# A change to a kernel

A Trainium2 kernel in raw Bass. Each change is traced through the code before it is run; then its result is given, and at the end why.

## The inputs

From the reference program:

~~~python
kernel_name = 'mk_cond_seq_d2_seqx_r8_9f6b7b'
~~~

The reference program's inputs, by name, type and shape:

~~~text
x: float32 [128, 32, 128]
cond_1024: float32 [128, 128]
L0_cond_Wqkv: float32 [128, 384]
L0_cond_bqkv: float32 [384]
L0_cond_Wproj: float32 [128, 128]
L0_cond_bproj: float32 [128]
L0_cond_W1: float32 [128, 512]
L0_cond_b1: float32 [512]
L0_cond_W2: float32 [512, 128]
L0_cond_b2: float32 [128]
L0_cond_Wt: float32 [128, 768]
L0_cond_bt: float32 [768]
L0_cond_g1: float32 [128]
L0_cond_be1: float32 [128]
L0_cond_g2: float32 [128]
L0_cond_be2: float32 [128]
L1_cond_norm1_w: float32 [128]
L1_cond_film1_w: float32 [128, 256]
L1_cond_film1_b: float32 [256]
L1_cond_q_w: float32 [128, 128]
L1_cond_q_b: float32 [128]
L1_cond_k_w: float32 [128, 128]
L1_cond_k_b: float32 [128]
L1_cond_v_w: float32 [128, 128]
L1_cond_v_b: float32 [128]
L1_cond_proj_w: float32 [128, 128]
L1_cond_proj_b: float32 [128]
L1_cond_norm2_w: float32 [128]
L1_cond_film2_w: float32 [128, 256]
L1_cond_film2_b: float32 [256]
L1_cond_mlp_w1: float32 [128, 512]
L1_cond_mlp_b1: float32 [512]
L1_cond_mlp_w2: float32 [512, 128]
L1_cond_mlp_b2: float32 [128]
~~~

## The kernel

This version passes the check below. Parts that the changes do not touch are left out, as marked.

~~~python
from contextlib import ExitStack
import concourse.bass as bass
from concourse import mybir
F32 = mybir.dt.float32
ALU = mybir.AluOpType
ACT = mybir.ActivationFunctionType
AX_X = mybir.AxisListType.X
P = 128
D = 128
NB = 128
L = 32
H, HD = 16, 8
FF = 512
NC = FF // P
TB = P // L
NT = NB * L // P
TG = 4
NG = NT // TG
GB = TG * TB
GN = TG * P
HQ = 4
VW = HD + 1
OW = H * VW
SCALE0 = HD ** -0.5
SCALE1 = D ** -0.5
W_NAMES = [("Wt", 6 * D), ("film1", 2 * D), ("film2", 2 * D), ("Wproj", D), ("v1", D), ("proj1", D),
           ("Wqkv", 3 * D), ("W1_0", FF), ("W2_0", FF), ("q1", D), ("k1", D), ("W1_1", FF), ("W2_1", FF)]
W_AT, W_ALL = {}, 0
# ... lines 29 to 31 left out
C_NAMES = [("bt", 6), ("g1", 1), ("be1", 1), ("g2", 1), ("be2", 1), ("bq", 1), ("bk", 1), ("bv", 1), ("b1_0", NC),
           ("n1", 1), ("n2", 1), ("f1b", 2), ("f2b", 2), ("q1b", 1), ("k1b", 1), ("v1b", 1), ("b1_1", NC)]
C_AT, C_ALL = {}, 0
# ... lines 35 to 37 left out
R_NAMES = ["gate0", "gate1", "bproj0", "b2_0", "bproj1", "b2_1"]
def build(nc, x, cond, weights, columns, rows, out):
    with ExitStack() as ctx:
        def sb(name, shape):
            return ctx.enter_context(nc.sbuf_tensor(name, shape, F32))
        def sem(name):
            return ctx.enter_context(nc.semaphore(name))
        gates_d = nc.dram_tensor("gates_scratch", [TB, 2, NT, D], F32, kind="Internal").ap()
        values_d = nc.dram_tensor("values_scratch", [2, GN, OW], F32, kind="Internal").ap()
        X = sb("X", [P, NT, D])
        gate = sb("gate", [P, 2, NT, D])
        W = sb("W", [P, W_ALL])
# ... lines 50 to 53 left out
        A, B = sb("A", [D, 4 * NB]), sb("B", [D, 4 * NB])
# ... lines 55 to 73 left out
        PT = sb("PT", [P, TG, GN])
# ... lines 75 to 79 left out
        bank = [ctx.enter_context(nc.psum_tensor(f"bank{i}", [P, 512], F32)) for i in range(8)]
# ... lines 81 to 94 left out
        gb_ready, xg_ready, y_ready, y_used, x_updated = (
            sem(n) for n in ("gb_ready", "xg_ready", "y_ready", "y_used", "x_updated"))
# ... lines 97 to 105 left out
        rden_ready, o_used, ot_ready, ot_moved = (sem(n) for n in ("rden_ready", "o_used", "ot_ready", "ot_moved"))
        qkv1_ready, qk1_moved, v1_moved, s1_ready, max1_ready, s1_used, p1_ready, den1_ready, rden1_ready, p1_scaled, pt1_ready, ssq_ready = (
            sem(n) for n in ("qkv1_ready", "qk1_moved", "v1_moved", "s1_ready", "max1_ready", "s1_used", "p1_ready", "den1_ready",
                             "rden1_ready", "p1_scaled", "pt1_ready", "ssq_ready"))
        u_ready, g_ready = sem("u_ready"), sem("g_ready")
        out_done = sem("out_done")
        def w(name, i=0, n=D):
            at = W_AT[name][0] + i * n
            return W[:, at:at + n]
        def c(name, i=0):
            at = C_AT[name][0] + i
            return col[:, at:at + 1]
        def r(name):
            return row[:, R_NAMES.index(name), :]
        def by_tile(ap):
            return ap.rearrange("p (t d) -> p t d", t=TG)
        def by_seq(ap):
            return ap.rearrange("p (b t) -> p b t", t=L)
        def over_keys(ap):
            return ap.unsqueeze(2).broadcast_to([P, TG, L])
        def wait(eng, s, n):
            if not isinstance(n, int) or n > 0:
                eng.wait_ge(s, n)
        def group_steps(eng, step, first=1, turns=3):
            for g in range(first):
                step(g, g % 2)
            with eng.Fori(0, turns) as i:
                step(i * 2 + first, first % 2)
                step(i * 2 + first + 1, (first + 1) % 2)
            for g in range(first + 2 * turns, NG):
                step(g, g % 2)
        def known(g, low, high):
            return not isinstance(g, int) or low <= g < high
        def x_group(gg):
            if isinstance(gg, int):
                g = gg % NG
                return slice(g * TG, (g + 1) * TG)
            return bass.ds(((gg) % NG) * TG, TG)
        def x_tile(gg, t):
            if isinstance(gg, int):
                return slice((gg % NG) * TG + t, (gg % NG) * TG + t + 1)
            return bass.ds((gg % NG) * TG + t, 1)
        def seqs(gg):
            if isinstance(gg, int):
                return slice(gg * GB, (gg + 1) * GB)
            return bass.ds(gg * GB, GB)
        def one(gg):
            return slice(gg, gg + 1) if isinstance(gg, int) else bass.ds(gg, 1)
# ... lines 154 to 165 left out
            def spread_q(g, p):
                wait(sp, s_ready, 4 * g - 4)
                sp.wait_ge(qkv_moved, 2 * g + 1)
                for a in range(HQ):
                    sp.dma_start(Qx[L * a:L * (a + 1), p, :, a, :], by_seq(Qs[L * a:L * (a + 1), p, :])).then_inc(q_spread[p], 16)
            def spread_v(g, p, k):
                sp.wait_ge(qkv_moved, 2 * g + 2)
                wait(sp, pv_done, 4 * g - 4)
                sp.dma_start(values_d[p].rearrange("(t x) w -> x t w", x=P),
                             Vs[:, p, :].rearrange("p (t w) -> p t w", t=TG)).then_inc(v_stored[p], 16)
                sp.wait_ge(v_stored[p], 16 * (k + 1))
                src = values_d[p].rearrange("(b l) (a w) -> a l b w", l=L, a=HQ)
                for a in range(HQ):
                    sp.dma_start(Vx[L * a:L * (a + 1), p, :, a, :], src[a]).then_inc(v_spread[p], 16)
# ... lines 180 to 188 left out
            def spread_gates(n, i, tiles):
                for b in range(TB):
                    sp.dma_start(gate[L * b:L * (b + 1), i, tiles, :].rearrange("p t d -> p (t d)"),
                                 gates_d[b:b + 1, i, tiles, :].rearrange("o t d -> o (t d)")
                                 .broadcast_to([L, (tiles.stop - tiles.start) * D])).then_inc(gates_in[n], 16)
# ... lines 194 to 215 left out
        def _(pool):
# ... lines 217 to 221 left out
            def power(gg, p, skipped=0):
                pool.wait_ge(v_ready, gg + 1)
                wait(pool, xhat_ready, gg - 1)
                pool.tensor_tensor(rstd[:, p, :], v_sb[:, p, :], minus_half[:, :], ALU.pow).then_inc(pool_chain, 1)
                pool.wait_ge(pool_chain, gg + 2 - skipped)
                pool.tensor_tensor(shift[:, p, :], mk[:, p, :], rstd[:, p, :], ALU.mult).then_inc(rstd_ready, 1)
            def add_shift(gg, p, phase=0, g=-1):
                pool.wait_ge(hA_ready, gg + 1)
                if phase == 0:
                    wait(pool, qkv_ready, 3 * (g + 1))
                elif phase == 2:
                    pool.wait_ge(qkv1_ready, 3 * (g + 1))
                else:
                    pool.wait_ge(u_ready, NC * ((phase // 2) * NG + g + 1))
                pool.tensor_tensor(by_seq(h[:, p, :]), by_seq(hA[:, p, :]),
                                   B[:, seqs(gg)].unsqueeze(2).broadcast_to([P, GB, L]), ALU.add).then_inc(h_ready, 1)
            def subtract_max(g, t):
                tile = 4 * g + t
                pool.wait_ge(smax_ready, tile + 1)
                pool.tensor_tensor(by_seq(Ss[:, 1, :]), by_seq(Sc[:, :]),
                                   smax[:, 1, :].unsqueeze(2).broadcast_to([P, TB * HQ, L]),
                                   ALU.subtract).then_inc(s_used[1], 1)
# ... lines 244 to 256 left out
            def add_gated(phase, g, p):
                gg = phase * NG + g
                pool.wait_ge(y_used, gg + 2)
                at = x_group(g) if isinstance(g, int) else bass.ds((gg + NG) % NG * TG, TG)
                pool.tensor_tensor(X[:, at, :], by_tile(yG[:, :]), by_tile(xg[:, p, :]), ALU.add).then_inc(x_updated, 1)
# ... lines 262 to 272 left out
            def attention0(g, p):
                add_shift(g + 2, p, 0, g)
                if known(g, 1, NG):
                    if p == 0:
                        pool.wait_ge(gates_in[1], 16 * TB)
# ... lines 278 to 280 left out
                first = isinstance(g, int) and g == 0
                if not first:
                    add_gated(0, g - 1, 1 - p)
                if known(g, 0, NG - 1):
                    subtract_max(g + 1, 1)
                if first:
# ... lines 287 to 291 left out
            def scale_rows(gg, p):
                pool.wait_ge(rstd_ready, gg + 1)
                if isinstance(gg, int) and gg == 2 * NG + 3:
                    pool.wait_ge(hT_ready, gg)
                else:
                    pool.wait_ge(hT_ready, gg - 1)
                at = x_group(gg % NG) if isinstance(gg, int) else bass.ds(gg % NG * TG, TG)
                pool.tensor_tensor(by_tile(xhat[:, p, :]), X[:, at, :],
                                   rstd[:, p, :].unsqueeze(2).broadcast_to([P, TG, D]), ALU.mult).then_inc(xhat_ready, 1)
            def power1(gg, p):
                pool.wait_ge(v_ready, gg + 1)
                wait(pool, xhat_ready, gg - 1)
                pool.tensor_tensor(rstd[:, p, :], v_sb[:, p, :], minus_half[:, :], ALU.pow).then_inc(rstd_ready, 1)
            def attention1(g, p):
                if isinstance(g, int) and g == 0:
                    pool.wait_ge(xg_ready, 2 * NG)
                    add_gated(1, 7, 1)
                power1(2 * NG + g + 3, 1 - p)
                scale_rows(2 * NG + g + 3, 1 - p)
                add_shift(2 * NG + g + 2, p, 2, g)
                keep(2, g, p)
            def mlp(phase):
                def step(g, p):
                    gg = phase * NG + g
                    first = isinstance(g, int) and g == 0
                    if phase == 1 and first:
                        power(gg + 3, 1 - p)
                        pool.wait_ge(gates_in[2], 16 * TB)
                        keep(1, 0, 0)
                        add_gated(0, 7, 1)
                        add_shift(gg + 2, p, phase, g)
                        return
                    if phase == 1 or known(g, 0, 6):
                        add_shift(gg + 2, p, phase, g)
                    if phase == 1:
                        power(gg + 3, 1 - p)
                    elif known(g, 0, 5):
                        power(gg + 3, 1 - p, NG)
                    if phase == 1:
                        add_gated(1, g - 1, 1 - p)
                    keep(phase, g, p)
                return step
# ... lines 334 to 338 left out
        def _(dve):
            links = [0]
            def link(ins):
                links[0] += 1
                ins.then_inc(dve_pre, 1)
                dve.wait_ge(dve_pre, links[0])
# ... lines 345 to 354 left out
            def row_stats(gg, tiles=range(TG)):
                for t in tiles:
                    last = dve.bn_stats(stats[:, t, :], X[:, x_tile(gg, t), :])
                if tiles[-1] == TG - 1:
                    last.then_inc(stats_done, 1)
# ... lines 360 to 375 left out
            def modulate(gg, p, stats_of=None):
                if stats_of is not None:
                    dve.wait_ge(stats_done, stats_of + 1)
                dve.wait_ge(hT_ready, gg + 1)
                wait(dve, h_ready, gg - 1)
                dve.tensor_tensor(by_seq(hA[:, p, :]), by_seq(hT_ps[:, :]),
                                  A[:, seqs(gg)].unsqueeze(2).broadcast_to([P, GB, L]), ALU.mult).then_inc(hA_ready, 1)
            def update(phase, g, p):
                gg = phase * NG + g
                dve.wait_ge(y_ready, gg + 1)
                if phase < 2:
                    dve.wait_ge(x_updated, gg + 1)
                    dve.tensor_tensor(by_tile(yG[:, :]), by_tile(y_ps[:, :]), gate[:, phase, x_group(g), :],
                                      ALU.mult).then_inc(y_used, 1)
                else:
                    dve.wait_ge(xg_ready, gg + 1)
                    dve.tensor_tensor(X[:, x_group(g), :], by_tile(y_ps[:, :]), by_tile(xg[:, p, :]),
                                      ALU.add).then_inc(x_updated, 1)
            def row_max(g, t):
                if t % 2 == 0:
                    dve.wait_ge(s_ready, 4 * g + t + 1)
                    S = bank[4]
                else:
                    dve.wait_ge(s_copied, 2 * g + t // 2 + 1)
                    S = Sc
                dve.tensor_reduce(smax[:, t % 2, :], by_seq(S[:, :]), AX_X, ALU.max).then_inc(smax_ready, 1)
            def subtract_max(g, t):
                dve.wait_ge(smax_ready, 4 * g + t + 1)
                dve.tensor_tensor(by_seq(Ss[:, 0, :]), by_seq(bank[4][:, :]),
                                  smax[:, 0, :].unsqueeze(2).broadcast_to([P, TB * HQ, L]),
                                  ALU.subtract).then_inc(s_used[0], 1)
            def turn(g, t):
                dve.wait_ge(s_used[t % 2], 2 * g + t // 2 + 1)
                wait(dve, pt_ready, 4 * g + t - 1)
                dve.transpose(St[:, t % 2, :], Ss[:, t % 2, :]).then_inc(st_ready, 1)
            def o_bank(half):
                return bank[6 + half][:, 0:2 * OW].rearrange("p (n w) -> p n w", w=VW)
            def invert_sums(g, half):
                dve.wait_ge(pv_done, 4 * g + 2 * half + 2)
                dve.reciprocal(rden[:, half, :].unsqueeze(2), o_bank(half)[:, :, HD:VW]).then_inc(rden_ready, 1)
            def normalise(g, p, half):
                dve.wait_ge(rden_ready, 2 * g + half + 1)
                dve.tensor_tensor(On[:, p, 2 * P * half:2 * P * (half + 1)].rearrange("p (n d) -> p n d", d=HD),
                                  o_bank(half)[:, :, 0:HD], rden[:, half, :].unsqueeze(2).broadcast_to([P, 2 * H, HD]),
                                  ALU.mult).then_inc(o_used, 1)
            def softmax1(g, p):
                dve.wait_ge(s1_ready, g + 1)
                dve.tensor_reduce(max1[:, :], by_seq(bank[7][:, 0:P]), AX_X, ALU.max).then_inc(max1_ready, 1)
                dve.wait_ge(max1_ready, g + 1)
                dve.tensor_tensor(by_seq(Ss[:, p, 0:P]), by_seq(bank[7][:, 0:P]), over_keys(max1[:, :]),
                                  ALU.subtract).then_inc(s1_used, 1)
            def normalise1(g, p):
                dve.wait_ge(p1_ready, g + 1)
                dve.tensor_reduce(den1[:, :], by_seq(St[:, p, 0:P]), AX_X, ALU.add).then_inc(den1_ready, 1)
                dve.wait_ge(den1_ready, g + 1)
                dve.reciprocal(rden1[:, :], den1[:, :]).then_inc(rden1_ready, 1)
                dve.wait_ge(rden1_ready, g + 1)
                dve.tensor_tensor(by_seq(St[:, p, P:2 * P]), by_seq(St[:, p, 0:P]), over_keys(rden1[:, :]),
                                  ALU.mult).then_inc(p1_scaled, 1)
                dve.wait_ge(p1_scaled, g + 1)
                if known(g, 2, NG):
                    dve.wait_ge(y_ready, 2 * NG + g - 1)
                dve.transpose(PT[:, p, 0:P], St[:, p, P:2 * P]).then_inc(pt1_ready, 1)
            def move_v1(g, p):
                dve.wait_ge(qkv1_ready, 3 * g + 3)
                if known(g, 2, NG):
                    dve.wait_ge(y_ready, 2 * NG + g - 1)
                dve.tensor_copy(Vs[:, p, 0:GN], bank[4][:, :]).then_inc(v1_moved, 1)
            def mean_square(gg, p):
                dve.wait_ge(ssq_ready, gg - 2 * NG - 2)
                wait(dve, rstd_ready, gg - 1)
                dve.tensor_scalar(v_sb[:, p, :], ssq[:, p, :], 1.0 / D, 1e-6, ALU.mult, ALU.add).then_inc(v_ready, 1)
            def first_stats(gg):
                dve.wait_ge(x_in[gg], 16)
                row_stats(gg)
                dve.wait_ge(stats_done, gg + 1)
                aggregate(gg, gg % 2, True)
            dve.wait_ge(condT_ready, 1)
            dve.tensor_copy(cT[:, :], bank[1][:, 0:NB]).then_inc(ct_ready, 1)
            first_stats(0)
            dve.wait_ge(exp_c, 1)
            link(dve.tensor_scalar(sT[:, :], eT[:, :], 1.0, None, ALU.add))
            link(dve.reciprocal(eT[:, :], sT[:, :]))
            dve.tensor_tensor(sT[:, :], cT[:, :], eT[:, :], ALU.mult).then_inc(y_used, 1)
            dve.wait_ge(col_in, 16)
            for n, (name, i) in enumerate((("bt", 1), ("bt", 4), ("f1b", 0), ("f2b", 0))):
                dve.tensor_scalar(one_plus[:, n:n + 1], c(name, i), 1.0, None, ALU.add)
            link(dve.tensor_scalar(q_bias[:, :], c("bq"), SCALE0, None, ALU.mult))
            dve.wait_ge(x_in[1], 16)
            row_stats(1)
            def film0(phase, g_, be, sh):
                dve.wait_ge(film_ready, phase + 1)
                at = slice(phase * NB, (phase + 1) * NB)
                scale_ps = bank[6][:, (2 * phase + 1) * NB:(2 * phase + 2) * NB]
                shift_ps = bank[6][:, 2 * phase * NB:(2 * phase + 1) * NB]
                link(dve.tensor_scalar(t_mul[:, :], scale_ps, one_plus[:, phase:phase + 1], c(be), ALU.add, ALU.mult))
                dve.tensor_scalar(A[:, at], scale_ps, one_plus[:, phase:phase + 1], c(g_), ALU.add, ALU.mult)
                dve.scalar_tensor_tensor(out=B[:, at], in0=shift_ps, scalar=c("bt", sh), in1=t_mul[:, :],
                                         op0=ALU.add, op1=ALU.add).then_inc(ab_ready, 1)
            film0(0, "g1", "be1", 0)
            dve.tensor_scalar(k_bias[:, :], r_mask[:, :], c("bk"), None, ALU.mult).then_inc(bias_ready, 1)
            dve.wait_ge(ab_ready, 1)
            modulate(0, 0)
            dve.wait_ge(stats_done, 2)
            aggregate(1, 1, True)
            dve.wait_ge(row_in, 16)
            dve.wait_ge(film_ready, 2)
            dve.tensor_tensor(gate_b[:, 0:D], bank[4][:, 0:D], r("gate0"), ALU.add)
            dve.tensor_tensor(gate_b[:, D:2 * D], bank[4][:, D:2 * D], r("gate1"), ALU.add).then_inc(gate_ready, 1)
            film0(1, "g2", "be2", 3)
            dve.tensor_copy(bcol[:, 0, :], c("bv").broadcast_to([D, D]))
            dve.tensor_copy(bcol[:, 1, :], c("v1b").broadcast_to([D, D]))
            dve.wait_ge(fold_ready, 1)
            dve.tensor_copy(vT[:, :], bank[5][:, 0:D]).then_inc(fold_copied, 1)
            dve.wait_ge(zeros_ready, 1)
            dve.wait_ge(qkv_ready, 1)
            for a in range(HQ):
                at = slice(L * a, L * (a + 1))
                last = dve.tensor_scalar(Qx[at, 0, :, a, :], by_seq(bank[2][at, :]), SCALE0, q_bias[at, :], ALU.mult, ALU.add)
            last.then_inc(q0_placed, 1)
            modulate(1, 1)
            first_stats(2)
            dve.wait_ge(fold_ready, 2)
            dve.tensor_copy(wvp[:, :], bank[5][:, D:2 * D])
            dve.tensor_tensor(r("bproj0"), bank[5][:, 2 * D:3 * D], r("bproj0"), ALU.add)
            dve.tensor_tensor(r("bproj1"), bank[5][:, 3 * D:4 * D], r("bproj1"), ALU.add).then_inc(rows_ready, 1)
            row_max(0, 0)
            subtract_max(0, 0)
            turn(0, 0)
            dve.wait_ge(film_ready, 3)
            for phase, (n_, f) in ((2, ("n1", "f1b")), (3, ("n2", "f2b"))):
                at = slice(phase * NB, (phase + 1) * NB)
                scale_ps = bank[7][:, (2 * phase - 4) * NB:(2 * phase - 3) * NB]
                shift_ps = bank[7][:, (2 * phase - 3) * NB:(2 * phase - 2) * NB]
                dve.tensor_scalar(A[:, at], scale_ps, one_plus[:, phase:phase + 1], c(n_), ALU.add, ALU.mult)
                last = dve.tensor_scalar(B[:, at], shift_ps, c(f, 1), None, ALU.add)
            last.then_inc(ab_ready, 1)
            row_max(0, 1)
            dve.wait_ge(x_in[3], 16)
            dve.wait_ge(x_in[4], 16)
            def attention0(g, p):
                first = isinstance(g, int) and g == 0
                modulate(g + 2, p)
                if not first:
                    invert_sums(g - 1, 1)
                turn(g, 1)
                row_max(g, 2)
                if not first:
                    normalise(g - 1, 1 - p, 1)
                subtract_max(g, 2)
                row_stats(g + 3)
                turn(g, 2)
                dve.wait_ge(stats_done, g + 4)
                row_max(g, 3)
                aggregate(g + 3, 1 - p, True)
                invert_sums(g, 0)
                turn(g, 3)
                if known(g, 0, NG - 1):
                    row_max(g + 1, 0)
                normalise(g, p, 0)
                if known(g, 0, NG - 1):
                    subtract_max(g + 1, 0)
                if not first:
                    if p == 0:
                        dve.wait_ge(gates_in[1], 16 * TB)
                    update(0, g - 1, 1 - p)
                if known(g, 0, NG - 1):
                    turn(g + 1, 0)
                    row_max(g + 1, 1)
                if first:
                    dve.wait_ge(gates_in[0], 16 * TB)
            def mlp(phase):
                def step(g, p):
                    gg = phase * NG + g
                    skipped = 0 if phase == 1 else NG
                    if isinstance(g, int) and g == 0:
                        if phase == 1:
                            invert_sums(7, 1)
                            normalise(7, 1, 1)
                        else:
                            softmax1(7, 1)
                            normalise1(7, 1)
                            update(2, 6, 0)
                    first = isinstance(g, int) and g == 0
                    if phase < 3 or known(g, 0, 5):
                        row_stats(gg + 3)
                    if first and phase == 1:
                        dve.wait_ge(stats_done, gg + 4)
                        aggregate(gg + 3, 1)
                        update(0, 7, 1)
                        dve.wait_ge(gates_in[2], 16 * TB)
                        modulate(gg + 2, p)
                    elif phase < 3 or known(g, 0, 5):
                        modulate(gg + 2, p, gg + 3 - skipped)
                        aggregate(gg + 3, 1 - p, False, skipped)
                    elif g < 6:
                        modulate(gg + 2, p)
                    if first and phase == 3:
                        update(2, 7, 1)
                    elif not first:
                        update(phase, g - 1, 1 - p)
                return step
            def attention1(g, p):
                first = isinstance(g, int) and g == 0
                if not first:
                    softmax1(g - 1, 1 - p)
                    normalise1(g - 1, 1 - p)
                move_v1(g, p)
                if first:
                    mean_square(2 * NG + g + 3, 1 - p)
                    update(1, 7, 1)
                modulate(2 * NG + g + 2, p)
                if not first:
                    mean_square(2 * NG + g + 3, 1 - p)
                if known(g, 2, NG):
                    update(2, g - 2, p)
            group_steps(dve, attention0)
            group_steps(dve, mlp(1))
            group_steps(dve, attention1, first=2)
            group_steps(dve, mlp(3), turns=2)
            dve.wait_ge(xg_ready, 4 * NG)
            for half in range(2):
                dve.wait_ge(y_ready, 4 * NG + half)
                lo, hi = 2 * half, 2 * half + 2
                dve.tensor_tensor(X[:, NT - TG + lo:NT - TG + hi, :], by_tile(bank[6 + half][:, :])[:, lo:hi, :],
                                  by_tile(xg[:, 1, :])[:, lo:hi, :], ALU.add).then_inc(x_updated, 1)
        @block.scalar
        def _(act):
            act.dma_start(col[:, :], columns).then_inc(col_in, 16)
            lo, hi = W_AT["Wproj"][0], W_AT["W1_0"][0]
            act.dma_start(W[:, lo:hi], weights[:, lo:hi]).then_inc(wrest_in, 16)
            act.wait_ge(consts_ready, 1)
            act.activation(warm[:, :], minus_half[:, 0:1], ACT.Exp)
            act.wait_ge(ct_ready, 1)
            act.activation(eT[:, :], cT[:, :], ACT.Exp, scale=-1.0).then_inc(exp_c, 1)
            act.dma_start(row[:, :, :], rows.unsqueeze(0).broadcast_to([P, len(R_NAMES), D])).then_inc(row_in, 16)
            def apply(gg, p):
                act.wait_ge(rstd_ready, gg + 1)
                if isinstance(gg, int) and gg == 3 * NG + 3:
                    act.wait_ge(hT_ready, gg)
                else:
                    wait(act, hT_ready, gg - 1)
                for t in range(TG):
                    last = act.activation(xhat[:, p, P * t:P * (t + 1)], X[:, x_tile(gg, t), :], ACT.Identity,
                                          bias=shift[:, p, t:t + 1], scale=rstd[:, p, t:t + 1])
                last.then_inc(xhat_ready, 1)
            def move_q(g, p, k):
                act.wait_ge(qkv_ready, 3 * g + 1)
                wait(act, q_spread[p], 16 * HQ * k)
                act.activation(Qs[:, p, :], bank[2][:, :], ACT.Identity, bias=q_bias[:, :], scale=SCALE0).then_inc(qkv_moved, 1)
            def move_k(g, p, copies=range(HQ)):
                act.wait_ge(qkv_ready, 3 * g + 2)
                wait(act, s_ready, 4 * g - 4)
                for q in copies:
                    last = act.activation(Kx[:, p, q, :], bank[3][:, :], ACT.Identity, bias=k_bias[:, q:q + 1],
                                          scale=r_mask[:, q:q + 1])
                    last.then_inc(kx_ready, 1)
            def move_v(g, p, k):
                act.wait_ge(qkv_ready, 3 * g + 3)
                wait(act, v_stored[p], 16 * k)
                vs = Vs[:, p, :].rearrange("p (n w) -> p n w", w=VW)
                act.activation(vs[:, :, 0:HD], bank[2][:, :].rearrange("p (n d) -> p n d", d=HD),
                               ACT.Copy).then_inc(qkv_moved, 1)
            def exps(g, t):
                tile = 4 * g + t
                act.wait_ge(st_ready, tile + 1)
                wait(act, pv_done, tile - 3)
                act.activation(PT[:, t, :], St[:, t % 2, :], ACT.Exp).then_inc(pt_ready, 1)
            def copy_scores(g, t):
                act.wait_ge(s_ready, 4 * g + t + 1)
                wait(act, s_used[1], 2 * g + t // 2)
                act.activation(Sc[:, :], bank[5][:, :], ACT.Copy).then_inc(s_copied, 1)
            def move_o(g, p):
                act.wait_ge(ot_ready, g + 1)
                act.activation(OTs[:, p, :], bank[1][:, :], ACT.Copy).then_inc(ot_moved, 1)
            def gelus(m, p, chunks=range(NC)):
                for n in chunks:
                    act.wait_ge(u_ready, NC * m + n + 1)
                    bias = c("b1_0" if m_layer[0] == 0 else "b1_1", n)
                    act.activation(gT[:, p, n, :], bank[2 + n][:, :], ACT.Gelu, bias=bias).then_inc(g_ready, 1)
            m_layer = [0]
            apply(0, 0)
            act.wait_ge(bias_ready, 1)
            act.dma_start(W[:, hi:], weights[:, hi:]).then_inc(wmlp_in, 16)
            apply(1, 1)
            act.wait_ge(qkv_ready, 2)
            vs = Vs[:, 0, :].rearrange("p (n w) -> p n w", w=VW)
            for half in range(2):
                act.activation(vs[:, 2 * H * half:2 * H * (half + 1), 0:HD],
                               bank[1][:, 2 * P * half:2 * P * (half + 1)].rearrange("p (n d) -> p n d", d=HD),
                               ACT.Copy).then_inc(qkv_moved, 1)
            act.wait_ge(qkv_ready, 3)
            move_k(0, 0)
            apply(2, 0)
            exps(0, 0)
            copy_scores(0, 1)
            move_q(1, 1, 0)
            def attention0(g, p, k):
                first = isinstance(g, int) and g == 0
                if known(g, 0, NG - 1):
                    move_k(g + 1, 1 - p, (0, 1))
                exps(g, 1)
                copy_scores(g, 3)
                if known(g, 0, NG - 1):
                    move_k(g + 1, 1 - p, (2, 3))
                if known(g, 0, NG - 1):
                    move_v(g + 1, 1 - p, k if p == 0 else k + 1)
                if not first:
                    move_o(g - 1, 1 - p)
                exps(g, 2)
                exps(g, 3)
                if known(g, 0, NG - 1):
                    apply(g + 3, 1 - p)
                if known(g, 0, NG - 1):
                    copy_scores(g + 1, 1)
                    exps(g + 1, 0)
                if known(g, 0, NG - 2):
                    move_q(g + 2, p, k if p == 0 else k + 1)
            attention0(0, 0, 0)
            with act.Fori(0, 2) as i:
                attention0(i * 2 + 1, 1, i)
                attention0(i * 2 + 2, 0, i + 1)
            for g in range(5, NG):
                attention0(g, g % 2, g // 2)
            def mlp(phase):
                def step(g, p):
                    m_layer[0] = phase // 2
                    m = (phase // 2) * NG + g
                    first = isinstance(g, int) and g == 0
                    if first and phase == 3:
                        exps1(7, 1)
                    gelus(m, p, (0, 1))
                    if first and phase == 1:
                        move_o(7, 1)
                    gelus(m, p, (2, 3))
                    if first and phase == 1:
                        apply(NG + 2, 0)
                    if phase < 3 or not isinstance(g, int) or g < 5:
                        apply(phase * NG + g + 3, 1 - p)
                return step
            def exps1(g, p):
                act.wait_ge(s1_used, g + 1)
                if known(g, 2, NG):
                    act.wait_ge(pt1_ready, g - 1)
                act.activation(St[:, p, 0:P], Ss[:, p, 0:P], ACT.Exp, scale=SCALE1).then_inc(p1_ready, 1)
            def sum_squares(gg, p, tiles):
                if tiles[0] == 0:
                    act.wait_ge(x_updated, gg - NG + 2)
                    act.wait_ge(v_ready, gg - 1)
                for t in tiles:
                    last = act.activation(squares[:, t, :], X[:, x_tile(gg, t), :], ACT.Square, accum_out=ssq[:, p, t:t + 1])
                if tiles[-1] == TG - 1:
                    last.then_inc(ssq_ready, 1)
            def move_qk1(g, p, which):
                act.wait_ge(qkv1_ready, 3 * g + which + 1)
                if which == 0:
                    act.activation(Qs[:, p, :], bank[2][:, :], ACT.Identity, bias=c("q1b")).then_inc(qk1_moved, 1)
                else:
                    act.activation(Kx[:, p, 0, :], bank[3][:, :], ACT.Identity, bias=c("k1b")).then_inc(qk1_moved, 1)
            def attention1(g, p):
                first = isinstance(g, int) and g == 0
                if not first:
                    exps1(g - 1, 1 - p)
                sum_squares(2 * NG + g + 3, 1 - p, (0, 1))
                move_qk1(g, p, 0)
                move_qk1(g, p, 1)
                sum_squares(2 * NG + g + 3, 1 - p, (2, 3))
            group_steps(act, mlp(1))
            group_steps(act, attention1, first=2)
            group_steps(act, mlp(3), turns=2)
        @block.tensor
        def _(pe):
            pe.wait_ge(consts_ready, 1)
            pe.wait_ge(cond_in, 16)
            pe.transpose(bank[1][:, 0:NB], c_tok[:, :], ident[:, :]).then_inc(condT_ready, 1)
            def rows_T(gg, p):
                pe.wait_ge(xhat_ready, gg + 1)
                wait(pe, hA_ready, gg)
                for t in range(TG):
                    last = pe.transpose(hT_ps[:, P * t:P * (t + 1)], xhat[:, p, P * t:P * (t + 1)], ident[:, :])
                last.then_inc(hT_ready, 1)
            pe.wait_ge(y_used, 1)
            pe.wait_ge(wt_in, 16)
            for n, i in enumerate((0, 1)):
                last = pe.matmul(bank[6][:, n * NB:(n + 1) * NB], w("Wt", i), sT[:, :], start=True, stop=True)
            last.then_inc(film_ready, 1)
            rows_T(0, 0)
            pe.wait_ge(ab_ready, 1)
            for n, i in enumerate((3, 4)):
                pe.matmul(bank[6][:, (n + 2) * NB:(n + 3) * NB], w("Wt", i), sT[:, :], start=True, stop=True)
            for n, i in enumerate((2, 5)):
                last = pe.matmul(bank[4][:, n * D:(n + 1) * D], sT[:, :], w("Wt", i), start=True, stop=True)
            last.then_inc(film_ready, 1)
            pe.wait_ge(wrest_in, 16)
            pe.transpose(bank[5][:, 0:D], w("v1"), ident[:, :]).then_inc(fold_ready, 1)
            def up(phase, g, p, chunks=range(NC)):
                m = (phase // 2) * NG + g
                pe.wait_ge(h_ready, phase * NG + g + 1)
                for n in chunks:
                    wait(pe, g_ready, NC * (m - 1) + n + 1)
                    last = pe.matmul(bank[2 + n][:, :], w(f"W1_{phase // 2}", n), h[:, p, :], start=True, stop=True)
                    last.then_inc(u_ready, 1)
            def queries0(g, p):
                pe.wait_ge(h_ready, g + 1)
                wait(pe, qkv_moved, 2 * g)
                pe.matmul(bank[2][:, :], w("Wqkv", 0), h[:, p, :], start=True, stop=True).then_inc(qkv_ready, 1)
            def keys0(g, p):
                wait(pe, kx_ready, HQ * g)
                pe.matmul(bank[3][:, :], w("Wqkv", 1), h[:, p, :], start=True, stop=True).then_inc(qkv_ready, 1)
            def values0(g, p):
                pe.wait_ge(qkv_moved, 2 * g + 1)
                for t in range(TG):
                    last = pe.matmul(bank[2][:, P * t:P * (t + 1)], h[:, p, P * t:P * (t + 1)], w("Wqkv", 2),
                                     start=True, stop=True)
                last.then_inc(qkv_ready, 1)
            def scores0(g, p, t):
                tile = 4 * g + t
                if t % 2 == 0:
                    wait(pe, s_used[0], 2 * g + t // 2)
                else:
                    wait(pe, s_copied, 2 * g + t // 2)
                for b in range(TB):
                    at = P * t + L * b
                    last = pe.matmul(bank[4 + t % 2][:, P * b:P * (b + 1)], Qx[:, p, TB * t + b, :, :].rearrange("p a t -> p (a t)"), Kx[:, p, :, at:at + L],
                                     start=True, stop=True)
                last.then_inc(s_ready, 1)
            def weigh0(g, p, t):
                tile = 4 * g + t
                pe.wait_ge(pt_ready, tile + 1)
                if t % 2 == 0:
                    wait(pe, o_used, 2 * g - 1 + t // 2)
                for q in range(HQ):
                    for b in range(TB):
                        at = (t % 2) * OW + q * HQ * VW
                        last = pe.matmul(bank[6 + t // 2][L * b:L * (b + 1), at:at + HQ * VW],
                                         PT[:, t, P * b + L * q:P * b + L * (q + 1)],
                                         Vx[:, p, TB * t + b, :, VW * q:VW * (q + 1)], start=True, stop=True)
                last.then_inc(pv_done, 1)
            def output_T(g, p):
                pe.wait_ge(o_used, 2 * g + 2)
                pe.wait_ge(y_used, g + 1)
                for t in range(TG):
                    last = pe.transpose(bank[1][:, P * t:P * (t + 1)], On[:, p, P * t:P * (t + 1)], ident[:, :])
                last.then_inc(ot_ready, 1)
            def project0(g, p):
                pe.wait_ge(ot_moved, g + 1)
                for t in range(TG):
                    last = pe.matmul(y_ps[:, P * t:P * (t + 1)], OTs[:, p, P * t:P * (t + 1)], w("Wproj"),
                                     start=True, stop=True)
                last.then_inc(y_ready, 1)
            queries0(0, 0)
            for t in range(TG):
                last = pe.matmul(bank[1][:, P * t:P * (t + 1)], h[:, 0, P * t:P * (t + 1)], w("Wqkv", 2), start=True, stop=True)
            last.then_inc(qkv_ready, 1)
            keys0(0, 0)
            rows_T(1, 1)
            for m, name in enumerate(("film1", "film2")):
                for n in range(2):
                    last = pe.matmul(bank[7][:, (2 * m + n) * NB:(2 * m + n + 1) * NB], w(name, n), cT[:, :], start=True, stop=True)
            last.then_inc(film_ready, 1)
            pe.wait_ge(fold_copied, 1)
            pe.matmul(bank[5][:, D:2 * D], vT[:, :], w("proj1"), start=True, stop=True)
            pe.matmul(bank[5][:, 2 * D:3 * D], bcol[:, 0, :], w("Wproj"), start=True, stop=True)
            pe.matmul(bank[5][:, 3 * D:4 * D], bcol[:, 1, :], w("proj1"), start=True, stop=True).then_inc(fold_ready, 1)
            pe.wait_ge(q0_placed, 1)
            pe.wait_ge(kx_ready, HQ)
            scores0(0, 0, 0)
            queries0(1, 1)
            pe.wait_ge(rows_ready, 1)
            scores0(0, 0, 1)
            def attention0(g, p, k):
                first = isinstance(g, int) and g == 0
                rows_T(g + 2, p)
                scores0(g, p, 2)
                if known(g, 0, NG - 1):
                    keys0(g + 1, 1 - p)
                else:
                    pe.wait_ge(wmlp_in, 16)
                    pe.wait_ge(qkv_moved, 2 * NG)
                    up(1, 0, 0, (0, 1))
                pe.wait_ge(v_spread[p], 16 * HQ * (k + 1))
                weigh0(g, p, 0)
                scores0(g, p, 3)
                if known(g, 0, NG - 1):
                    values0(g + 1, 1 - p)
                if not first:
                    output_T(g - 1, 1 - p)
                weigh0(g, p, 1)
                if known(g, 0, NG - 1):
                    pe.wait_ge(q_spread[1 - p], 16 * HQ * (k + 1))
                    pe.wait_ge(kx_ready, HQ * (g + 2))
                    scores0(g + 1, 1 - p, 0)
                if not known(g, 0, NG - 1):
                    pe.wait_ge(s_copied, 2 * NG)
                    pe.wait_ge(s_used[0], 2 * NG)
                    up(1, 0, 0, (2, 3))
                if not first:
                    project0(g - 1, 1 - p)
                if known(g, 0, NG - 1):
                    scores0(g + 1, 1 - p, 1)
                if known(g, 0, NG - 2):
                    queries0(g + 2, p)
                weigh0(g, p, 2)
                weigh0(g, p, 3)
            attention0(0, 0, 0)
            with pe.Fori(0, 2) as i:
                attention0(i * 2 + 1, 1, i)
                attention0(i * 2 + 2, 0, i + 1)
            for g in range(5, NG):
                attention0(g, g % 2, g // 2)
            def down(phase, g, p, y=(y_ps, y_ps)):
                gg, m = phase * NG + g, (phase // 2) * NG + g
                pe.wait_ge(g_ready, NC * (m + 1))
                if phase == 1:
                    pe.wait_ge(y_used, gg + 1)
                elif y[0] is y_ps:
                    pe.wait_ge(x_updated, gg + 1)
                for t in range(TG):
                    if y[0] is not y_ps and t == TG // 2:
                        last.then_inc(y_ready, 1)
                    for n in range(NC):
                        last = pe.matmul(y[t // 2][:, P * t:P * (t + 1)], gT[:, p, n, P * t:P * (t + 1)],
                                         w(f"W2_{phase // 2}", n), start=(n == 0), stop=(n == NC - 1))
                last.then_inc(y_ready, 1)
            def qkv1(g, p):
                pe.wait_ge(h_ready, 2 * NG + g + 1)
                wait(pe, qk1_moved, 2 * g)
                pe.matmul(bank[2][:, :], w("q1"), h[:, p, :], start=True, stop=True).then_inc(qkv1_ready, 1)
                pe.matmul(bank[3][:, :], w("k1"), h[:, p, :], start=True, stop=True).then_inc(qkv1_ready, 1)
                wait(pe, v1_moved, g)
                for t in range(TG):
                    last = pe.matmul(bank[4][:, P * t:P * (t + 1)], h[:, p, P * t:P * (t + 1)], wvp[:, :],
                                     start=True, stop=True)
                last.then_inc(qkv1_ready, 1)
            def scores1(g, p):
                pe.wait_ge(qk1_moved, 2 * g + 2)
                wait(pe, s1_used, g)
                for t in range(TG):
                    for b in range(TB):
                        at = slice(P * t + L * b, P * t + L * (b + 1))
                        last = pe.matmul(bank[7][L * b:L * (b + 1), L * t:L * (t + 1)], Qs[:, p, at], Kx[:, p, 0, at],
                                         start=True, stop=True)
                last.then_inc(s1_ready, 1)
            def wait_values1(g):
                pe.wait_ge(pt1_ready, g + 1)
                pe.wait_ge(v1_moved, g + 1)
                pe.wait_ge(x_updated, 2 * NG + g + 1)
            def values1(p):
                for t in range(TG):
                    for b in range(TB):
                        rows_of = slice(L * b, L * (b + 1))
                        last = pe.matmul(y_ps[rows_of, P * t:P * (t + 1)], PT[rows_of, p, L * t:L * (t + 1)],
                                         Vs[rows_of, p, P * t:P * (t + 1)], start=True, stop=True)
                last.then_inc(y_ready, 1)
            def mlp(phase):
                def step(g, p):
                    gg = phase * NG + g
                    first = isinstance(g, int) and g == 0
                    if first and phase == 1:
                        output_T(7, 1)
                    elif first:
                        up(phase, g, p, (0, 1))
                        wait_values1(6)
                        values1(0)
                        up(phase, g, p, (2, 3))
                    elif not (phase == 1 and isinstance(g, int) and g == 1):
                        up(phase, g, p)
                    if first and phase == 1:
                        up(1, 1, 1, (0, 1))
                        project0(7, 1)
                        up(1, 1, 1, (2, 3))
                    if phase < 3 or not isinstance(g, int) or g < 6:
                        rows_T(gg + 2, p)
                    if not first:
                        down(phase, g - 1, 1 - p)
                    elif phase == 3:
                        wait_values1(7)
                        values1(1)
                return step
            def attention1(g, p):
                first = isinstance(g, int) and g == 0
                if first:
                    pe.wait_ge(g_ready, NC * NG)
                qkv1(g, p)
                if first:
                    down(1, 7, 1)
                rows_T(2 * NG + g + 2, p)
                if known(g, 2, NG):
                    wait_values1(g - 2)
                scores1(g, p)
                if known(g, 2, NG):
                    values1(p)
            group_steps(pe, mlp(1), first=2)
            group_steps(pe, attention1, first=2)
            group_steps(pe, mlp(3), turns=2)
            down(3, 7, 1, (bank[6], bank[7]))
def kernel(x, cond_1024, L0_cond_Wqkv, L0_cond_bqkv, L0_cond_Wproj, L0_cond_bproj, L0_cond_W1, L0_cond_b1,
           L0_cond_W2, L0_cond_b2, L0_cond_Wt, L0_cond_bt, L0_cond_g1, L0_cond_be1, L0_cond_g2, L0_cond_be2,
           L1_cond_norm1_w, L1_cond_film1_w, L1_cond_film1_b, L1_cond_q_w, L1_cond_q_b, L1_cond_k_w, L1_cond_k_b,
           L1_cond_v_w, L1_cond_v_b, L1_cond_proj_w, L1_cond_proj_b, L1_cond_norm2_w, L1_cond_film2_w,
           L1_cond_film2_b, L1_cond_mlp_w1, L1_cond_mlp_b1, L1_cond_mlp_w2, L1_cond_mlp_b2):
    import numpy as np
    import concourse.bacc as bacc
    from concourse.bass_utils import run_bass_kernel_spmd
    def by_a(m):
        return m.reshape(m.shape[:-1] + (HQ, HQ, HD)).swapaxes(-3, -2).reshape(m.shape)
    def chunks(m):
        return m.reshape(-1, P, m.shape[-1]).swapaxes(0, 1).reshape(P, -1)
    wqkv = np.asarray(L0_cond_Wqkv).reshape(D, 3, D)
    bqkv = np.asarray(L0_cond_bqkv).reshape(3, D)
    bt = np.asarray(L0_cond_bt).reshape(6, D)
    ws = {"Wt": L0_cond_Wt, "film1": L1_cond_film1_w, "film2": L1_cond_film2_w, "Wproj": L0_cond_Wproj,
          "v1": L1_cond_v_w, "proj1": L1_cond_proj_w, "Wqkv": by_a(wqkv).reshape(D, 3 * D), "W1_0": L0_cond_W1,
          "W2_0": chunks(np.asarray(L0_cond_W2)), "q1": L1_cond_q_w, "k1": L1_cond_k_w, "W1_1": L1_cond_mlp_w1,
          "W2_1": chunks(np.asarray(L1_cond_mlp_w2))}
    cs = {"bt": bt, "g1": L0_cond_g1, "be1": L0_cond_be1, "g2": L0_cond_g2, "be2": L0_cond_be2, "bq": by_a(bqkv[0]),
          "bk": by_a(bqkv[1]), "bv": bqkv[2], "b1_0": L0_cond_b1, "n1": L1_cond_norm1_w, "n2": L1_cond_norm2_w,
          "f1b": L1_cond_film1_b, "f2b": L1_cond_film2_b, "q1b": L1_cond_q_b, "k1b": L1_cond_k_b, "v1b": L1_cond_v_b,
          "b1_1": L1_cond_mlp_b1}
    rs = {"gate0": bt[2], "gate1": bt[5], "bproj0": L0_cond_bproj, "b2_0": L0_cond_b2, "bproj1": L1_cond_proj_b,
          "b2_1": L1_cond_mlp_b2}
    arrays = {
        "x": np.ascontiguousarray(np.asarray(x).reshape(NB * L, D)),
        "cond": np.ascontiguousarray(np.asarray(cond_1024)),
        "weights": np.ascontiguousarray(np.concatenate([np.asarray(ws[n]) for n, _ in W_NAMES], axis=1)),
        "columns": np.ascontiguousarray(np.concatenate([np.asarray(cs[n]).reshape(-1, D) for n, _ in C_NAMES], axis=0).T),
        "rows": np.ascontiguousarray(np.stack([np.asarray(rs[n]) for n in R_NAMES])),
    }
    nc = bacc.Bacc("TRN2", target_bir_lowering=False, num_devices=1)
    aps = [nc.dram_tensor(n, a.shape, mybir.dt.from_np(a.dtype), kind="ExternalInput").ap() for n, a in arrays.items()]
    out = nc.dram_tensor("out", (NB * L, D), F32, kind="ExternalOutput").ap()
    build(nc, *aps, out)
    result = run_bass_kernel_spmd(nc, [arrays], core_ids=[0])
    return result.results[0]["out"].reshape(NB, L, D)
~~~

## The check

Each version is built for the chip and then run in the instruction-level simulator with its race detector on. The run must end, and the outputs must be finite and agree with the reference within bounds. A version can fail by a data race, a semaphore race, a deadlock, NaN or inf, wrong values, a read of memory that it has not written, or a refusal by the build. The simulator fills memory that was never written with NaN and refuses most reads of bytes that still belong to an earlier tile.

## Change 1, to the kernel above

~~~diff
--- before.py
+++ after.py
@@ -579,16 +579,15 @@
                 first = isinstance(g, int) and g == 0
                 if not first:
                     softmax1(g - 1, 1 - p)
+                if known(g, 2, NG):
+                    update(2, g - 2, p)
+                if not first:
                     normalise1(g - 1, 1 - p)
                 move_v1(g, p)
+                mean_square(2 * NG + g + 3, 1 - p)
                 if first:
-                    mean_square(2 * NG + g + 3, 1 - p)
                     update(1, 7, 1)
                 modulate(2 * NG + g + 2, p)
-                if not first:
-                    mean_square(2 * NG + g + 3, 1 - p)
-                if known(g, 2, NG):
-                    update(2, g - 2, p)
             group_steps(dve, attention0)
             group_steps(dve, mlp(1))
             group_steps(dve, attention1, first=2)
~~~

### Trace

1. One hunk, in DVE's `attention1(g, p)`.
   - `update(2, g - 2, p)` moves from last place to between `softmax1(g - 1, ...)` and `normalise1(g - 1, ...)`. It touches y_ps, xg[p], X, y_ready, xg_ready and x_updated.
   - `mean_square(2 * NG + g + 3, 1 - p)` for g ≥ 1 moves ahead of `modulate`. It touches v_sb, ssq, ssq_ready, rstd_ready and v_ready. At g = 0 its place relative to `update(1, 7, 1)` and `modulate` is unchanged.

2. Loop coverage. `group_steps(dve, attention1, first=2)` runs g = 0 and 1 as integers, then three turns for 2..7. `known(g, 2, NG)` is false at 0 and 1 and true in the loop, so updates 0..5 are issued, once each and in the same order. Update 6 remains at the start of `mlp(3)` and update 7 after it.

3. Does the earlier update wait for something DVE produces only later in the same trip? It waits y_ready ≥ 2NG+g-1, which is 17 at g = 2. That increment is `values1(p)` in PE's `attention1(g)`, behind qkv1(g), rows_T(2NG+g+2), wait_values1(g-2) and scores1(g).
   - At g = 2, qkv1 needs h_ready 19, qk1_moved 4 and v1_moved 2. `move_v1(1)` gave the last in trip 1, and `add_shift(18)` ran in Pool's trip 0.
   - rows_T(20) needs hA_ready 20, from modulate(19) in trip 1, and xhat_ready 21. The latter comes from Pool's trip 1, after mean_square(20), also DVE trip 1.
   - wait_values1(0) needs pt1_ready 1 (normalise1(0), trip 1), v1_moved 1 and x_updated 17, already reached by the phase 1 updates with the initial count that the waits imply.

4. scores1(2) needs s1_used 2, which is softmax1(1). That call still precedes the moved update in trip 2. It also needs qk1_moved 6: ACT runs `exps1(1)`, `sum_squares(21, ..., (0, 1))`, then move_qk1(2). exps1 needs s1_used 2. sum_squares needs x_updated 15 and v_ready 20, both earlier. Thus values1(0) does not need normalise1(1) or move_v1(2), and no cycle forms.

5. Last trip, g = 7: y_ready 22 follows values1(5). Its wait x_updated 22 needs updates through 4, completed in DVE trip 6; pt1_ready 6 is normalise1(5), trip 6. scores1(7) needs s1_used 7, softmax1(6), ahead of the update. ACT's sum_squares(26) needs x_updated 20, update 2, made in trip 4. This closes too.

6. xg_ready: update g-2 waits 2NG+g-1, from `keep(2, g - 2, p)` on Pool. The body of keep is left out; its printed place is Pool trip g-2, behind add_shift(2NG+g), whose hA_ready comes from DVE trip g-2. Nothing printed there asks for a later trip.

7. Does mean_square before modulate make a cycle? At g = 1, mean_square(20) waits ssq_ready 2 and rstd_ready 19. sum_squares(20) finishes after move_qk1(1), fed by qkv1(1): h_ready 18 (Pool's `mlp(1)`, group 7), qk1_moved 2. None needs modulate(19). The rstd increment for 18 comes from an earlier Pool step. At g = 7, ssq_ready 8 needs qkv1(7), whose h_ready 24 is Pool trip 5. Pool itself takes power1 before add_shift, agreeing with the new order.

8. Memory. X group g-2 is written earlier. Its keep read is closed by `dve.wait_ge(xg_ready, gg + 1)`; its normalisation reads lie upstream of the h and y chain that y_ready proves. Later `sum_squares` reads on ACT wait x_updated. y_ps is rewritten only after wait_values1's x_updated wait.

9. Could delayed neighbours lose a guard? normalise1 keeps its own waits, including y_ready before overwriting PT, and move_v1 keeps y_ready 2NG+g-1 before Vs. v_sb and ssq reuse keeps rstd_ready and v_ready waits. The Trainium skill's VectorE page says pipeline drain does not make a same-engine read-after-write safe; none of the moved calls reads a neighbour's fresh output without its existing semaphore.

10. Counts: x_updated changes producer from Pool to DVE at value 17→18. update(2, 0) waits y_ready 17, and that matmul waited x_updated 17, so Pool's last increment precedes it. v_ready remains DVE's in the same order. Bank use is unchanged: bank 7 by s1_used, bank 4 by v1_moved.

11. The riskiest move is the update ahead of normalise1; softmax1 before it, with s1_used, feeds scores1 and closes the cycle question. No fault found; the forecast is a pass, with unseen keep the remaining doubt.

Verdict before the run: it passes the check (chance of passing: 91 in 100).

### Result

The version failed with a data race.

~~~text
PsumBankConflict: PSUM bank conflict (core 0): PE WRITE(bank4) and the earlier DVE READ(bank4) both use PSUM bank 4, partitions 0-31, and nothing orders them: the earlier instruction is DVE instruction #455 and engine PE is only synchronized with DVE instructions through #454.
Prior Instruction I-1651 : DVE TensorCopy wait:S[y_ready]>=R[DVE_tmp_1621] out=[dt.float32@Vs_set+576:[[1152, 128], [1, 512]]] in=[dt.float32@bank4_set:[[512, 128], [1, 512]]]  update:S[v1_moved]++1
Current Instruction I-4060 :  PE Matmult wait:S[g_ready]>=31 out=[dt.float32@bank4_set:[[512, 128], [1, 512]]] in=[dt.float32@h_set:[[1024, 128], [1, 512]], dt.float32@W_set+3584:[[4352, 128], [1, 128]]] start_tensor_calc=True stop_tensor_calc=True tile_size=(128, 128) tile_position=(0, 0)  update:S[u_ready]++1
~~~

## Trying a fix

The message pairs DVE #455, a TensorCopy out of bank 4 that raises v1_moved, with a PE Matmult waiting g_ready>=31. NC * (m - 1) + n + 1 = 31 gives m = 8, n = 2: `up(phase, g, p, (2, 3))` in phase 3, g = 0. Before it, `wait_values1(6)` proves only v1_moved 7 and x_updated 23. `move_v1(7)` makes v1_moved 8. Formerly update(2, 5), which makes x_updated 23, followed that copy, so the wait covered it. The moved `update(2, g - 2, p)` now precedes it. Within attention1, `wait(pe, v1_moved, g)` guards bank 4; this hand-over has no such guard. The repair can supply v1_moved 8 before chunk 2; a wait there leaves the new DVE order and chunks 0, 1 untouched.

~~~diff
--- before.py
+++ after.py
@@ -937,4 +937,5 @@
                         wait_values1(6)
                         values1(0)
+                        pe.wait_ge(v1_moved, NG)
                         up(phase, g, p, (2, 3))
                     elif not (phase == 1 and isinstance(g, int) and g == 1):
~~~

The wait needs `move_v1(7)`, which follows normalise1(6), already demanded as pt1_ready 7. The copy itself needs qkv1_ready 24 and y_ready 22, both from PE's attention1(7), so no cycle appears. No count changes. Banks 2 and 3 are covered by qk1_moved 16 in scores1(7), and values1(1) waits x_updated 24 itself. The remaining risk is another order once lent by the late update inside a left-out helper such as keep or aggregate. Chance of passing: 90 in 100.

The patched version passed the check.

The run confirms that the added wait clears the reported conflict and that no other fault stops the check; the patched version was not run on a chip. The patch cures the fault: PE now awaits the copy's own increment before writing the bank. It keeps the whole change and gives up only a start of chunks 2 and 3 before that copy, though chunk 3 writes another bank. The printed lines show no second place to mend. The try's "proves only" left out that `wait_values1(6)` also waits for `pt1_ready` 7; that increment comes from the transpose in `normalise1(6)`, just before the copy, so it does not cover the copy either.

## Why change 1 failed

The deciding rule is in the message and on the Trainium skill's PSUM page: when two engines touch one bank in the same 32-partition quadrant, something must order them. Before the change, DVE's program order supplied that through an increment made after the copy. `h_ready` gives no substitute, since it leads back only to `modulate(24)`. The page reports wrong data and status 1004 on overlap, so a run on a chip could return wrong data.

The trace in hindsight. Step 10 went wrong with "bank 4 by v1_moved". That holds inside `qkv1`, but it was assumed for every later writer of bank 4, and no step visited `up` in `mlp(3)`, which had no such wait.

Step 9 asked whether the delayed neighbours keep their own waits. It did not ask who had relied on the moved call's increment to cover them. Step 10 had the starting count in hand, from which the value in `wait_values1(6)` could be traced to its update. Listing bank 4's next writer after `move_v1(7)` would have exposed the gap.

The deadlock steps, 3 to 5 and 7, recount correctly; they answered the other question.

To carry over. When a call that increments a semaphore moves earlier in an engine's order, list the instructions it now precedes and check that each waiter on that semaphore did not also rely on it as proof that they were done. Follow the last trip into the next phase's first writer of the same bank.
